# A change to a kernel

A Trainium2 kernel in raw Bass. Each change is traced through the code before it is run; then its result is given, and at the end why.

## The inputs

From the reference program:

~~~python
kernel_name = 'mk_decoder_preln_d2_seqx_r8_2e7b72'
~~~

The reference program's inputs, by name, type and shape:

~~~text
x: float32 [128, 64, 128]
ctx_1024: float32 [128, 64, 128]
mask_BxSxS2_ff0: float32 [128, 64, 64]
L0_attn_Wq: float32 [128, 1024]
L0_attn_Wkv: float32 [128, 128]
L0_attn_Wout: float32 [1024, 128]
L0_attn_bout: float32 [128]
L0_attn_rel_emb: float32 [32, 16]
L0_xattn_Wq: float32 [128, 128]
L0_xattn_bq: float32 [128]
L0_xattn_Wk: float32 [128, 128]
L0_xattn_bk: float32 [128]
L0_xattn_Wv: float32 [128, 128]
L0_xattn_bv: float32 [128]
L0_xattn_Wo: float32 [128, 128]
L0_xattn_bo: float32 [128]
L0_ffn_clip_x: float32 [1]
L0_ffn_clip_down: float32 [1]
L0_ffn_w_gate: float32 [352, 128]
L0_ffn_w_up: float32 [352, 128]
L0_ffn_w_down: float32 [128, 352]
L1_attn_norm1_w: float32 [128]
L1_attn_norm2_w: float32 [128]
L1_attn_g_wq: float32 [128, 128]
L1_attn_g_kv_down: float32 [128, 32]
L1_attn_g_k_up: float32 [32, 32]
L1_attn_g_v_up: float32 [32, 32]
L1_attn_g_wo: float32 [128, 128]
L1_attn_l_wq: float32 [128, 128]
L1_attn_l_wk: float32 [128, 32]
L1_attn_l_wv: float32 [128, 32]
L1_attn_l_wo: float32 [128, 128]
L1_xattn_Wq: float32 [128, 1024]
L1_xattn_bq: float32 [1024]
L1_xattn_Wk: float32 [128, 1024]
L1_xattn_bk: float32 [1024]
L1_xattn_Wv: float32 [128, 1024]
L1_xattn_bv: float32 [1024]
L1_xattn_Wo: float32 [1024, 128]
L1_xattn_bo: float32 [128]
L1_ffn_weight: float32 [128, 128]
L1_ffn_aux_weight1: float32 [128, 128]
L1_ffn_aux_weight2: float32 [128, 128]
L1_ffn_bias: float32 [128]
~~~

## The kernel

This version passes the check below. Parts that the changes do not touch are left out, as marked.

~~~python
from contextlib import ExitStack
import numpy as np
import concourse.bass as bass
from concourse import mybir
F32 = mybir.dt.float32
BF16 = mybir.dt.bfloat16
ALU = mybir.AluOpType
ACT = mybir.ActivationFunctionType
AX = mybir.AxisListType
P = 128
D = 128
S = 64
HEADS = 16
DH = 64
# ... lines 15 to 59 left out
CW = sum(w for _, _, w in CONSTS.values())
def after(eng, sem, t, back=0, per=1):
    if isinstance(t, int) and t - back < 0:
        return
    eng.wait_ge(sem, (t - back + 1) * per)
def gate(k, eng):
    eng.sem_inc(k["gates"], 1)
def landed(eng, sems, t, s, back=0):
    if isinstance(t, int) and t - back < 0:
        return
    eng.wait_ge(sems[s], (t - s - back) * 8 + 16)
def skewed(eng, n, pieces, unroll=2, whole_blocks=False):
    deepest = max(lag for lag, _ in pieces)
    start = min(-(-(deepest + 4) // unroll) * unroll, n)
    def step(u, parity):
        for lag, piece in pieces:
            t = u - lag
            if not isinstance(t, int) or 0 <= t < n:
                piece(t, (parity - lag) % unroll)
    for u in range(start):
        step(u, u % unroll)
    if start < n:
        if whole_blocks:
            eng.addr_align(256, max_nops=0)
        with eng.Fori(start // unroll, n // unroll) as i:
            for m in range(unroll):
                step(i * unroll + m, m)
    for u in range(n, n + deepest):
        step(u, u % unroll)
def tile_of(tensor, t):
    return tensor[:, t * D:(t + 1) * D] if isinstance(t, int) else tensor[:, bass.ds(t * D, D)]
# ... lines 91 to 128 left out
def load_late_weights(k, sp, loaded):
# ... lines 130 to 134 left out
    for to, frm in parts:
        sp.dma_start(to, frm, allow_slow_non_contiguous=True).then_inc(loaded, 16)
    sp.wait_ge(loaded, 16 * len(parts))
def setup(k, res, first):
# ... lines 139 to 141 left out
    k["X"] = sb("x", [P, k["NT"] * D])
    k["H"] = sb("h", [P, k["NT"] * D])
# ... lines 144 to 173 left out
    with ExitStack() as ctx:
# ... lines 175 to 202 left out
        def load(dst, src):
            loads.append((dst, src))
        load(k["constant"][:, :], dr["constants"])
        load(rel[:, :], dr["L0_attn_rel_emb"])
        load(k["a_wq"][:, :], dr["L0_attn_Wq"])
        for c in range(2):
            load(k["a_wkk"][:, c, :], dr["L0_attn_Wkv"][:, 0:DH])
        load(k["a_wv"][:, :], dr["L0_attn_Wkv"][:, DH:2 * DH])
        load(k["a_wo"][:, :, :], dr["L0_attn_Wout"].rearrange("(c p) n -> p c n", p=P))
        load(xwo[:, :, :], dr["L1_xattn_Wo"].rearrange("(c p) n -> p c n", p=P))
        load(k["l_bias"][:, :], dr["L1_ffn_bias"].rearrange("(p a) -> p a", a=1))
        for n, name in enumerate(("L0_attn_bout", "L0_xattn_bo", "L1_xattn_bo")):
            load(rows[0:1, n, :], dr[name].rearrange("(a n) -> a n", a=1))
        for name, dst in (("L0_xattn_Wq", "cwq"), ("L0_xattn_Wk", "cwk"), ("L0_xattn_Wv", "cwv"),
                          ("L0_xattn_Wo", "cwo"), ("L1_ffn_weight", "lw"),
                          ("L1_ffn_aux_weight1", "la1"), ("L1_ffn_aux_weight2", "la2")):
            load(sq[dst][:, :], dr[name])
        for name, dst in (("L0_xattn_bq", k["c_bq"]), ("L0_xattn_bk", k["c_bk"])):
            load(dst[:, :], dr[name].rearrange("(p a) -> p a", a=1))
        load(cbv[:, :], dr["L0_xattn_bv"].rearrange("(p a) -> p a", a=1))
        for n, name in enumerate(("L0_ffn_clip_x", "L0_ffn_clip_down")):
            load(k["f_clip"][:, n:n + 1], dr[name].rearrange("(a n) -> a n", a=1).to_broadcast([P, 1]))
        for n, name in enumerate(("L0_ffn_w_gate", "L0_ffn_w_up")):
            for c, (f0, fn) in enumerate(FCH):
                load(fw[0:fn, 3 * n + c, 0:D], dr[name][f0:f0 + fn, :])
        load(fw[:, 6, :], dr["L0_ffn_w_down"])
        for n, name in enumerate(("L1_attn_norm1_w", "L1_attn_norm2_w")):
            load(nw[:, n:n + 1], dr[name].rearrange("(p a) -> p a", a=1))
        load(raw_s[0][:, 0:D], dr["L1_attn_g_wq"])
        load(kvd[:, :], dr["L1_attn_g_kv_down"])
        load(kvup[:, 0:32], dr["L1_attn_g_k_up"])
        load(kvup[:, 32:64], dr["L1_attn_g_v_up"])
        load(raw_s[1][:, 0:D], dr["L1_attn_l_wq"])
        load(raw_s[1][:, D:D + 32], dr["L1_attn_l_wk"])
        load(raw_s[1][:, D + 32:D + 64], dr["L1_attn_l_wv"])
        for n, name in enumerate(("L1_attn_g_wo", "L1_attn_l_wo")):
            for pair in range(2):
                for q in range(4):
                    load(k["s_wo"][n][pair * 64 + q * 16:pair * 64 + q * 16 + 16, :],
                         dr[name][pair * 64:pair * 64 + 64, :].rearrange("(g r d) c -> r g d c", g=2, d=HD)[q])
        load(xbv[:, :], dr["L1_xattn_bv"].rearrange("(c p) -> p c", p=P))
        with nc.Block() as block:
            @block.sync
            def _(sp):
                sp.dma_start(*loads[0]).then_inc(first_loaded, 16)
                for to, frm in loads[2::2]:
                    sp.dma_start(to, frm, allow_slow_non_contiguous=True).then_inc(loaded, 16)
                for c0 in range(0, k["NT"], 8):
                    n = min(8, k["NT"] - c0)
                    sp.dma_start(k["X"][:, c0 * D:(c0 + n) * D].rearrange("p (t d) -> p t d", d=D),
                                 dr["x"].rearrange("(t p) d -> p t d", p=P)[:, c0:c0 + n, :]).then_inc(x_loaded, 16)
                sp.wait_ge(loaded, 16 * (len(loads) - 2))
                sp.wait_ge(x_loaded, 16 * -(-k["NT"] // 8))
# ... lines 256 to 370 left out
def new_norm(nc, ctx, prefix):
    sb, ps, sem = allocator(nc, ctx, prefix + "n")
    return {"stats": sb("stats", [P, 2, 6]), "mv": sb("mv", [P, 2, 2]), "ve": sb("ve", [P, 2]), "rstd": sb("rstd", [P, 2]),
            "xn": sb("xn", [P, 2, D]), "xT": sb("xT", [P, 2, P]),
            "stats_done": sem("stats"), "mv_done": sem("mean_var"), "ve_done": sem("var_eps"), "rstd_done": sem("rstd"),
            "xn_done": sem("normed"), "xT_psum": sem("xT_psum"), "xT_done": sem("xT")}
# ... lines 377 to 388 left out
def norm_apply(norm, dve, src, t, s):
    after(dve, norm["rstd_done"], t)
    after(dve, norm["xT_psum"], t, 2)
    dve.tensor_scalar(norm["xn"][:, s, :], src, norm["mv"][:, s, 0:1], norm["rstd"][:, s:s + 1],
                      ALU.subtract, ALU.mult).then_inc(norm["xn_done"], 1)
def wide_self_attention(k):
    nc, NT, X = k["nc"], k["NT"], k["X"]
    ident = const(k, "ident")
    scale = float(DH) ** -0.5
    with ExitStack() as ctx:
        sb, ps, sem = allocator(nc, ctx, "sa")
        norm = new_norm(nc, ctx, "sa")
        qT = sb("qT", [P, 2, 8, P])
        kT = sb("kT", [P, 2, P])
        vx = sb("vx", [P, 4, 2, DH])
# ... lines 404 to 407 left out
        pt = sb("pt", [P, 2, 2, 4, 2, S])
# ... lines 409 to 413 left out
        oo = [ps("oo0"), ps("oo1")]
        yy = ps("yy")
        q_psum, q_done, kv_psum, k_done, v_done = sem("q_psum"), sem("q"), sem("kv_psum"), sem("k"), sem("v")
        s_psum, biased, max_done, shifted = sem("scores_psum"), sem("scores"), sem("row_max"), sem("shifted")
        exp_done, sum_done, inv_done, prob_done = sem("exp"), sem("row_sum"), sem("inverse"), sem("probs")
        p_psum, p_done, o_psum, o_done = sem("probsT_psum"), sem("probsT"), sem("outT_psum"), sem("outT")
        y_psum, xb_done, x_done = sem("y_psum"), sem("x_plus_bias"), sem("x")
        with nc.Block() as block:
            @block.tensor
            def _(pe):
                def turn(t, four):
                    s = four % 2
                    after(pe, norm["xn_done"], t)
                    after(pe, k_done, t, 1)
                    after(pe, v_done, t, 1, per=3)
                    pe.transpose(misc[:, 0:P], norm["xn"][:, s, :], ident).then_inc(norm["xT_psum"], 1)
                def key_value(t, four):
                    s = four % 2
                    xT = norm["xT"]
                    after(pe, norm["xT_done"], t)
                    pe.matmul(misc[:, P:2 * P], k["a_wkk"][:, :, :].rearrange("p a b -> p (a b)"), xT[:, s, :], start=True, stop=True)
                    pe.matmul(misc[:, 2 * P:2 * P + DH], xT[:, s, :], k["a_wv"][:, :], start=True, stop=True).then_inc(kv_psum, 1)
                def queries(t, four):
# ... lines 437 to 444 left out
                def scores(t, four):
                    s = four % 2
                    after(pe, q_done, t, per=2)
                    after(pe, k_done, t)
# ... lines 449 to 453 left out
                                last = pe.matmul(qs[e][i, ch * S:(ch + 1) * S], qT[r, s, ch, i], kT[r, s, i], start=True, stop=True)
                    last.then_inc(s_psum, 1)
                def turn_probs(t, four):
                    s = four % 2
                    after(pe, prob_done, t)
                    for e in range(2):
                        after(pe, p_done, t, 1, per=2)
                        for m in range(4):
                            last = pe.transpose(pp[e][:, m * P:(m + 1) * P],
                                                sc[:, s, e, 2 * m:2 * m + 2, :].rearrange("p a b -> p (a b)"), ident)
                        last.then_inc(p_psum, 1)
                def attend(t, four):
                    s = four % 2
                    after(pe, v_done, t, per=3)
                    after(pe, p_done, t, per=2)
                    after(pe, o_done, t, 1, per=2)
                    gate(k, pe)
                    for b in range(2):
                        for u in range(2):
                            for e in range(2):
                                r = slice(u * 64, u * 64 + 64)
                                last = pe.matmul(oo[u][e * 64:e * 64 + 64, :].rearrange("p (m b i) -> p m b i", m=4, b=2)[:, :, b, :],
                                                 vx[r, four, (b + u) % 2, :], pt[r, s, e, :, b, :], start=True, stop=True)
                    last.then_inc(o_psum, 1)
                def output(t, four):
                    s = four % 2
                    after(pe, o_done, t, per=2)
                    after(pe, x_done, t, 1)
# ... lines 482 to 488 stand in the diff
                    s = four % 2
                    after(act, norm["xT_psum"], t)
                    after(act, q_psum, t, 2, per=2)
                    act.activation(norm["xT"][:, s, :], misc[:, 0:P], ACT.Copy).then_inc(norm["xT_done"], 1)
                def key_value(t, four):
                    s = four % 2
                    after(act, kv_psum, t)
                    after(act, s_psum, t, 2)
                    act.activation(kT[:, s, :], misc[:, P:2 * P], ACT.Copy).then_inc(k_done, 1)
                    after(act, o_psum, t, 4)
                    act.activation(vx[:, four, 0, :], misc[:, 2 * P:2 * P + DH], ACT.Copy).then_inc(v_done, 1)
                    for r in range(2):
                        act.activation(vx[r * 64:r * 64 + 64, four, 1, :], misc[64 - r * 64:128 - r * 64, 2 * P:2 * P + DH],
                                       ACT.Copy).then_inc(v_done, 1)
                def queries(t, four):
                    s = four % 2
                    after(act, s_psum, t, 2)
                    for b in range(2):
                        act.wait_ge(q_psum, t * 2 + b + 1)
                        act.activation(qT[:, s, 4 * b:4 * b + 4, :].rearrange("p c i -> p (c i)"), qs[b][:, :], ACT.Copy).then_inc(q_done, 1)
                def exponent(t, four):
                    s = four % 2
                    after(act, shifted, t)
                    act.activation(sc[:, s, :, :, :], sc[:, s, :, :, :], ACT.Exp).then_inc(exp_done, 1)
                def probsT(t, four):
                    s = four % 2
                    after(act, o_psum, t, 2)
                    for e in range(2):
                        act.wait_ge(p_psum, t * 2 + e + 1)
                        act.activation(pt[:, s, e, :, :, :].rearrange("p m b i -> p (m b i)"), pp[e][:, :], ACT.Copy).then_inc(p_done, 1)
                def outT(t, four):
                    s = four % 2
                    after(act, o_psum, t)
# ... lines 522 to 528 stand in the diff
                    norm_measure(k, norm, dve, tile_of(X, t), t, four % 2)
                def apply(t, four):
                    norm_apply(norm, dve, tile_of(X, t), t, four % 2)
                def softmax(t, four):
                    s = four % 2
                    after(dve, s_psum, t)
                    after(dve, p_psum, t, 2, per=2)
                    for e in range(2):
                        dve.scalar_tensor_tensor(out=sc[:, s, e, :, :], in0=qs[e][:, :].rearrange("p (c j) -> p c j", j=S), scalar=scale,
                                                 in1=k["a_bias"][:, e, :, :], op0=ALU.mult, op1=ALU.add).then_inc(biased, 1)
                    v = sc[:, s, :, :, :].rearrange("p e c j -> p (e c) j")
                    after(dve, biased, t, per=2)
                    dve.tensor_reduce(mx[:, s, :], v, AX.X, ALU.max).then_inc(max_done, 1)
                    after(dve, max_done, t)
                    dve.tensor_tensor(v, v, bcast(mx[:, s, :], 2, S), ALU.subtract).then_inc(shifted, 1)
                def sums(t, four):
                    s = four % 2
                    after(dve, exp_done, t)
                    dve.tensor_reduce(sm[:, s, :], sc[:, s, :, :, :].rearrange("p e c j -> p (e c) j"), AX.X, ALU.add).then_inc(sum_done, 1)
                    after(dve, sum_done, t)
                    after(dve, prob_done, t, 2)
                    dve.reciprocal(rs[:, s, :], sm[:, s, :]).then_inc(inv_done, 1)
                def residual(t, four):
                    s = four % 2
                    after(dve, y_psum, t)
                    after(dve, xb_done, t)
                    dve.tensor_tensor(tile_of(X, t), yy[:, 0:D], xb[:, s, :], ALU.add).then_inc(x_done, 1)
                def copy_x(t, four):
                    s = four % 2
                    after(dve, x_done, t, 2)
                    dve.tensor_tensor(xb[:, s, :], tile_of(X, t), k["a_row"][:, :], ALU.add).then_inc(xb_done, 1)
                skewed(dve, NT, [(5, residual), (0, measure), (2, softmax), (0, apply), (4, copy_x), (2, sums)], 4)
            @block.gpsimd
            def _(pool):
# ... lines 563 to 569 left out
                skewed(pool, NT, [(0, rsqrt), (2, normalise)], 4)
def wide_cross_attention(k):
    nc, NT, X = k["nc"], k["NT"], k["X"]
    ident = const(k, "ident")
    scale = float(DH) ** -0.5
    with ExitStack() as ctx:
        sb, ps, sem = allocator(nc, ctx, "xa")
        norm = new_norm(nc, ctx, "xa")
        last = new_norm(nc, ctx, "la")
        th = sb("th", [P, 2, P])
        out = sb("out", [P, 2, D])
        product_psum, tanh_done, back_psum, out_done = sem("product_psum"), sem("tanh"), sem("back_psum"), sem("out")
        stored = [sem(f"stored{s}") for s in range(2)]
        cT = sb("cT", [P, 2, P])
        qT = sb("qT", [P, 2, 8, P])
        kT = sb("kT", [P, 2, 8, P])
        vx = sb("vx", [P, 4, 2, 4, 2, DH])
        sc = sb("sc", [P, 2, 2, 8, S])
        mx = sb("mx", [P, 2, 16])
        sm = sb("sm", [P, 2, 16])
        rs = sb("rs", [P, 2, 16])
        pt = sb("pt", [P, 2, 2, 4, 2, S])
        oT = sb("oT", [P, 2, 2, 4, P])
        xb = sb("xb", [P, 2, D])
        misc = ps("misc")
        qs = [ps("qs0"), ps("qs1")]
        pp = [ps("pp0"), ps("pp1")]
        oo = [ps("oo0"), ps("oo1")]
        yy = ps("yy")
        ctx_in = [sem(f"ctx_in{s}") for s in range(2)]
        q_psum, q_done, k_psum, k_done, v_psum, v_done = sem("q_psum"), sem("q"), sem("k_psum"), sem("k"), sem("v_psum"), sem("v")
        s_psum, max_done, shifted = sem("scores_psum"), sem("row_max"), sem("shifted")
        exp_done, sum_done, inv_done, prob_done = sem("exp"), sem("row_sum"), sem("inverse"), sem("probs")
        p_psum, p_done, o_psum, o_done = sem("probsT_psum"), sem("probsT"), sem("outT_psum"), sem("outT")
        y_psum, xb_done, x_done = sem("y_psum"), sem("x_plus_bias"), sem("x")
        with nc.Block() as block:
            @block.sync
            def _(sp):
                def load(t, s):
                    after(sp, k_psum, t, 2, per=2)
                    after(sp, v_psum, t, 2, per=2)
                    at = slice(t * P, (t + 1) * P) if isinstance(t, int) else bass.ds(t * P, P)
                    sp.dma_start(cT[:, s, :], k["ctxT"][at, :]).then_inc(ctx_in[s], 16)
                def store(t, s):
                    after(sp, out_done, t)
# ... lines 615 to 621 stand in the diff
            def _(pe):
                def turn(t, four):
                    s = four % 2
# ... lines 625 to 661 stand in the diff
                    for b in range(2):
                        after(pe, shifted, t, 1, per=2)
                        for c in range(4):
                            ch = 4 * b + c
                            final = pe.matmul(qs[b][:, c * P:(c + 1) * P], k["x_wq"][:, ch * P:(ch + 1) * P],
                                             norm["xT"][:, s, :], start=True, stop=True)
                        final.then_inc(q_psum, 1)
                def keys(t, four):
# ... lines 670 to 676 stand in the diff
                                             cT[:, s, :], start=True, stop=True)
                        final.then_inc(k_psum, 1)
                def scores(t, four):
                    s = four % 2
                    after(pe, q_done, t, per=2)
                    after(pe, k_done, t, per=2)
                    gate(k, pe)
                    for ch in range(8):
                        for e in range(2):
                            for b in range(2):
                                r, i = slice(e * 64, e * 64 + 64), slice(b * 64, b * 64 + 64)
                                final = pe.matmul(qs[e][i, ch * S:(ch + 1) * S], qT[r, s, ch, i], kT[r, s, ch, i], start=True, stop=True)
                    final.then_inc(s_psum, 1)
# ... lines 690 to 696 stand in the diff
                                                sc[:, s, e, 2 * m:2 * m + 2, :].rearrange("p a b -> p (a b)"), ident)
                        final.then_inc(p_psum, 1)
# ... lines 699 to 705 stand in the diff
                            for u in range(2):
# ... lines 707 to 737 stand in the diff
                    after(act, product_psum, t)
                    after(act, back_psum, t, 2)
# ... lines 740 to 748 stand in the diff
                    act.activation(sc[:, s, :, :, :], sc[:, s, :, :, :], ACT.Exp, scale=scale).then_inc(exp_done, 1)
                def probsT(t, four):
                    s = four % 2
                    after(act, o_psum, t, 2)
                    for e in range(2):
                        act.wait_ge(p_psum, t * 2 + e + 1)
                        act.activation(pt[:, s, e, :, :, :].rearrange("p m b i -> p (m b i)"), pp[e][:, :], ACT.Copy).then_inc(p_done, 1)
                def outT(t, four):
                    s = four % 2
                    after(act, o_psum, t)
# ... lines 759 to 765 stand in the diff
                    norm_measure(k, norm, dve, tile_of(X, t), t, four % 2)
                def apply(t, four):
                    norm_apply(norm, dve, tile_of(X, t), t, four % 2)
                def queries(t, four):
                    s = four % 2
                    after(dve, s_psum, t, 2)
                    for b in range(2):
                        dve.wait_ge(q_psum, t * 2 + b + 1)
                        dve.tensor_tensor(qT[:, s, 4 * b:4 * b + 4, :], qs[b][:, :].rearrange("p (c i) -> p c i", c=4),
                                          bcast(k["x_bq"][:, 4 * b:4 * b + 4], 2, P), ALU.add).then_inc(q_done, 1)
                def keys(t, four):
                    s = four % 2
                    after(dve, s_psum, t, 2)
                    for b in range(2):
                        dve.wait_ge(k_psum, t * 2 + b + 1)
                        dve.tensor_tensor(kT[:, s, 4 * b:4 * b + 4, :], pp[b][:, :].rearrange("p (c i) -> p c i", c=4),
                                          bcast(k["x_bk"][:, 4 * b:4 * b + 4], 2, P), ALU.add).then_inc(k_done, 1)
                def softmax(t, four):
                    s = four % 2
                    after(dve, s_psum, t)
                    for e in range(2):
                        dve.tensor_reduce(mx[:, s, 8 * e:8 * e + 8], qs[e][:, :].rearrange("p (c j) -> p c j", j=S),
                                          AX.X, ALU.max).then_inc(max_done, 1)
                    after(dve, p_psum, t, 2, per=2)
                    for e in range(2):
                        dve.wait_ge(max_done, t * 2 + e + 1)
                        dve.tensor_tensor(sc[:, s, e, :, :], qs[e][:, :].rearrange("p (c j) -> p c j", j=S),
                                          bcast(mx[:, s, 8 * e:8 * e + 8], 2, S), ALU.subtract).then_inc(shifted, 1)
                def sums(t, four):
                    s = four % 2
                    after(dve, exp_done, t)
                    dve.tensor_reduce(sm[:, s, :], sc[:, s, :, :, :].rearrange("p e c j -> p (e c) j"), AX.X, ALU.add).then_inc(sum_done, 1)
                    after(dve, sum_done, t)
                    after(dve, prob_done, t, 2)
                    dve.reciprocal(rs[:, s, :], sm[:, s, :]).then_inc(inv_done, 1)
# ... lines 801 to 807 stand in the diff
                    s = four % 2
                    after(dve, x_done, t, 2)
                    dve.tensor_tensor(xb[:, s, :], tile_of(X, t), k["x_row"][:, :], ALU.add).then_inc(xb_done, 1)
                def measure_last(t, four):
                    after(dve, x_done, t)
                    gate(k, dve)
                    norm_measure(k, last, dve, tile_of(X, t), t, four % 2)
                def apply_last(t, four):
                    norm_apply(last, dve, tile_of(X, t), t, four % 2)
                def finish(t, four):
                    s = four % 2
# ... lines 819 to 826 stand in the diff
                    norm_rsqrt(k, norm, pool, t, four % 2)
                def normalise(t, four):
                    s = four % 2
                    after(pool, inv_done, t)
                    v = sc[:, s, :, :, :].rearrange("p e c j -> p (e c) j")
                    pool.tensor_tensor(v, v, bcast(rs[:, s, :], 2, S), ALU.mult).then_inc(prob_done, 1)
                def rsqrt_last(t, four):
                    norm_rsqrt(k, last, pool, t, four % 2)
                skewed(pool, NT, [(0, rsqrt), (5, rsqrt_last), (2, normalise)], 4)
def narrow_cross_attention(k):
    nc, NT, X = k["nc"], k["NT"], k["X"]
    ident = const(k, "ident")
    quarter = const(k, "head_of_quarter")
    scale = float(HD) ** -0.5
    with ExitStack() as ctx:
        sb, ps, sem = allocator(nc, ctx, "ca")
        norm = new_norm(nc, ctx, "ca")
        cx = sb("cx", [P, 2, D])
        xcT = sb("xcT", [P, 2, 2 * P])
        mask = sb("mask", [P, 2, S])
        qT = sb("qT", [P, 2, P])
        kT = sb("kT", [P, 2, P])
        kz = sb("kz", [P, 2, 4, P])
        vz = sb("vz", [P, 4, 2, 4, 64])
        vo = sb("vo", [P, 2, 32])
        sc = sb("sc", [P, 4, HEADS, S])
        mx = sb("mx", [P, 2, HEADS])
        pt = sb("pt", [P, 2, 8, P])
# ... lines 855 to 866 left out
        xT_psum, xT_done, qkv_psum, q_done, k_done, kz_done = (sem("xcT_psum"), sem("xcT"), sem("qkv_psum"), sem("q"),
                                                               sem("k"), sem("k_blocks"))
        v_done, s_psum, biased, max_done, shifted = (sem("v"), sem("scores_psum"), sem("scores"), sem("row_max"), sem("shifted"))
        exp_done, p_psum, p_done, a_psum, inv_done, o_done = (sem("exp"), sem("probsT_psum"), sem("probsT"),
                                                              sem("outT_psum"), sem("inverse"), sem("outT"))
        y_psum, xb_done, x_done, off_done = sem("y_psum"), sem("x_plus_bias"), sem("x"), sem("offset")
        with nc.Block() as block:
            @block.sync
            def _(sp):
                def load(t, s):
                    at = slice(t * P, (t + 1) * P) if isinstance(t, int) else bass.ds(t * P, P)
                    after(sp, xT_psum, t, 2)
                    sp.dma_start(cx[:, s, :], k["dram"]["ctx_1024"][at, :]).then_inc(ctx_in[s], 16)
                    after(sp, biased, t, 2, per=2)
                    sp.dma_start(mask[:, s, :], k["dram"]["mask"][at, :]).then_inc(mask_in[s], 16)
                def keep(t, s):
                    at = slice(t * P, (t + 1) * P) if isinstance(t, int) else bass.ds(t * P, P)
                    after(sp, xT_done, t)
                    sp.dma_start(k["ctxT"][at, :], xcT[:, s, P:2 * P]).then_inc(kept[s], 16)
                skewed(sp, NT, [(2, keep), (0, load)])
                for s in range(2):
                    sp.wait_ge(kept[s], 16 * len(range(s, NT, 2)))
            @block.tensor
            def _(pe):
                def turn(t, four):
# ... lines 892 to 894 left out
                    after(pe, xT_done, t, 1)
                    after(pe, x_done, t, 7)
                    pe.transpose(m1[:, 0:P], norm["xn"][:, s, :], ident).then_inc(norm["xT_psum"], 1)
                    pe.transpose(m1[:, P:2 * P], cx[:, s, :], ident).then_inc(xT_psum, 1)
                def project(t, four):
                    s = four % 2
                    after(pe, xT_done, t)
                    after(pe, q_done, t, 1)
                    after(pe, k_done, t, 1)
                    after(pe, v_done, t, 1, per=4)
# ... lines 905 to 907 left out
                def scores(t, four):
# ... lines 909 to 919 left out
                def attend(t, four):
                    s = four % 2
                    after(pe, v_done, t, per=4)
                    after(pe, p_done, t, per=2)
                    after(pe, o_done, t, 1)
                    pe.wait_ge(biased, min(t + 4, NT) * 2 if isinstance(t, int) else (t + 4) * 2)
                    gate(k, pe)
                    for b in range(2):
                        for q in range(2):
                            for c in range(4):
                                i = slice(b * 64, b * 64 + 64)
                                pe.matmul(num[c * 32:c * 32 + 32, i], vz[:, four, b, c, q * 16:q * 16 + 32], pt[:, s, 2 * c + q, i],
                                          start=(q == 0), stop=(q == 1))
                    for q in range(2):
                        for c in range(4):
                            last = pe.matmul(den[c * 32:c * 32 + 32, :], vo[:, q, :], pt[:, s, 2 * c + q, :],
                                             start=(q == 0), stop=(q == 1))
                    last.then_inc(a_psum, 1)
                def turn_probs(t, four):
                    after(pe, exp_done, t)
                    for b in range(2):
                        after(pe, p_done, t, 1, per=2)
# ... lines 942 to 946 left out
                def output(t, four):
                    s = four % 2
                    after(pe, o_done, t)
                    after(pe, x_done, t, 1)
                    pe.wait_ge(xT_done, min(t + 7, NT) if isinstance(t, int) else t + 7)
# ... lines 952 to 954 left out
                skewed(pe, NT, [(3, scores), (2, project), (1, turn), (6, attend), (5, turn_probs), (7, output)], 4)
            @block.scalar
            def _(act):
                def turned(t, four):
                    s = four % 2
                    after(act, xT_psum, t)
                    after(act, qkv_psum, t, 2)
                    landed(act, kept, t, s, 2)
                    act.activation(xcT[:, s, :], m1[:, 0:2 * P], ACT.Copy).then_inc(xT_done, 1)
                def queries_keys(t, four):
# ... lines 965 to 967 left out
                    act.activation(kT[:, s, :], m2[:, P:2 * P], ACT.Identity, bias=k["c_bk"][:, 0:1]).then_inc(k_done, 1)
                    after(act, s_psum, t, 2)
                    act.activation(qT[:, s, :], m2[:, 0:P], ACT.Identity, bias=k["c_bq"][:, 0:1], scale=scale).then_inc(q_done, 1)
                def values(t, four):
                    after(act, a_psum, t, 4)
                    for r in range(2):
                        for b in range(2):
                            act.activation(vz[r * 64:r * 64 + 64, four, b, :, :].rearrange("p c (q w) -> p (c q) w", q=2)[:, :, r * HD:r * HD + HD],
                                           m2[b * 64:b * 64 + 64, 2 * P:3 * P].rearrange("p (n e d) -> p n e d", e=2, d=HD)[:, :, r, :],
                                           ACT.Copy).then_inc(v_done, 1)
                def exponent(t, four):
                    after(act, shifted, t)
                    act.activation(sc[:, four, :, :], sc[:, four, :, :], ACT.Exp).then_inc(exp_done, 1)
                def probsT(t, four):
                    s = four % 2
                    after(act, a_psum, t, 2)
                    for b in range(2):
                        act.wait_ge(p_psum, t * 2 + b + 1)
                        act.activation(pt[:, s, 4 * b:4 * b + 4, :].rearrange("p a b -> p (a b)"), pp[b][:, :], ACT.Copy).then_inc(p_done, 1)
                def apply(t, four):
                    s = four % 2
                    after(act, off_done, t)
                    after(act, norm["xT_psum"], t, 2)
# ... lines 991 to 994 left out
                skewed(act, NT, [(2, queries_keys), (1, turned), (2, values), (4, exponent), (5, probsT), (0, apply)], 4)
            @block.vector
            def _(dve):
                def measure(t, four):
# ... lines 999 to 1005 left out
                def softmax(t, four):
# ... lines 1007 to 1024 left out
                def residual(t, four):
# ... lines 1026 to 1028 left out
                    dve.tensor_tensor(tile_of(X, t), m1[:, 2 * P:3 * P], xb[:, s, :], ALU.add).then_inc(x_done, 1)
# ... lines 1030 to 1036 left out
                skewed(dve, NT, [(8, residual), (0, measure), (3, softmax), (6, normalise), (0, offset)], 4)
            @block.gpsimd
            def _(pool):
# ... lines 1040 to 1045 left out
                def blocks(t, four):
                    s = four % 2
                    after(pool, k_done, t)
                    after(pool, s_psum, t, 2)
                    pool.tensor_tensor(kz[:, s, :, :], bcast(kT[:, s, :], 1, 4), bcast(quarter, 2, P), ALU.mult).then_inc(kz_done, 1)
                def copy_x(t, four):
                    after(pool, x_done, t, 2)
                    pool.tensor_tensor(xb[:, four % 2, :], tile_of(X, t), k["c_row"][:, :], ALU.add).then_inc(xb_done, 1)
                skewed(pool, NT, [(4, shift), (0, rsqrt), (2, blocks), (6, copy_x)], 4)
def ffn(k):
    nc, NT, X, H = k["nc"], k["NT"], k["X"], k["H"]
    ident = const(k, "ident")
    NG = NT // GROUP
    GW = GROUP * P
    with ExitStack() as ctx:
        sb, ps, sem = allocator(nc, ctx, "ff")
        HT = sb("hidden", [P, 3, NT * P])
# ... lines 1063 to 1089 left out
        with nc.Block() as block:
            @block.scalar
            def _(act):
                act.activation(sig[:, :], k["f_clip"][:, :], ACT.Exp, scale=-1.0).then_inc(e_done, 1)
                act.activation(identb[:, :], ident, ACT.Copy)
                def apply(g, s):
# ... lines 1096 to 1099 left out
                skewed(act, NG, [(2, apply)], 4)
            @block.vector
            def _(dve):
# ... lines 1103 to 1116 left out
                def largest(g, s):
                    after(dve, normed, g, per=GROUP)
                    cols = slice(g * GW, (g + 1) * GW) if isinstance(g, int) else bass.ds(g * GW, GW)
                    to = xmax[:, g:g + 1] if isinstance(g, int) else xmax[:, bass.ds(g, 1)]
                    dve.tensor_reduce(to, H[:, cols], AX.X, ALU.max, apply_absolute_value=True).then_inc(top_done, 1)
                skewed(dve, NG, [(2, offsets), (0, statistics), (4, largest), (0, mean_variance)], 4)
# ... lines 1123 to 1130 left out
            def _(pool):
# ... lines 1132 to 1138 left out
                skewed(pool, NG, [(0, rsqrt)], 4)
                pool.wait_ge(top_done, NG + 1)
                pool.partition_all_reduce(alltop[:, 0:1], top[:, 0:1], P, bass.bass_isa.ReduceOp.max).then_inc(all_done, 1)
        with ExitStack() as c2:
# ... lines 1143 to 1150 left out
            r1, r2, q_done, t_psum, t_done = sem2("rounded"), sem2("clipped"), sem2("quantised"), sem2("xT_psum"), sem2("xT")
            g_psum, u_psum, s_done, h_done = sem2("gate_psum"), sem2("up_psum"), sem2("silu"), sem2("hidden")
            top2, all2 = sem2("top"), sem2("all_top")
            def group_of(tensor, g):
                return tensor[:, g * GW:(g + 1) * GW] if isinstance(g, int) else tensor[:, bass.ds(g * GW, GW)]
            with nc.Block() as block:
                @block.vector
                def _(dve):
# ... lines 1159 to 1162 left out
                    def hidden(c):
                        f0, fn = FCH[c]
                        def piece(g, s):
                            dve.wait_ge(u_psum, g * 3 + c + 1)
                            dve.wait_ge(s_done, g * 3 + c + 1)
                            cols = slice(g * GW, (g + 1) * GW) if isinstance(g, int) else bass.ds(g * GW, GW)
# ... lines 1169 to 1171 left out
                    def largest(g, s):
                        cols = slice(g * GW, (g + 1) * GW) if isinstance(g, int) else bass.ds(g * GW, GW)
                        at = slice(g, g + 1) if isinstance(g, int) else bass.ds(g, 1)
# ... lines 1175 to 1177 left out
                    skewed(dve, NG, [(5, hidden(0)), (2, integers), (5, hidden(1)), (5, hidden(2)), (6, largest)], 4)
# ... lines 1179 to 1184 left out
                def _(pool):
# ... lines 1186 to 1189 left out
                    skewed(pool, NG, [(1, clipped)], 4)
# ... lines 1191 to 1193 left out
                def _(pe):
                    def turn(g, s):
# ... lines 1196 to 1207 left out
                    skewed(pe, NG, [(3, turn), (4, products)], 4)
                @block.scalar
                def _(act):
                    def scaled(g, s):
                        after(act, q_done, g, 4)
                        act.activation(xr[:, s, :], group_of(H, g), ACT.Copy, bias=MAGIC, scale=sinv[:, 0:1]).then_inc(r1, 1)
                    def turned(g, s):
                        after(act, t_psum, g)
                        after(act, u_psum, g, 2, per=3)
                        act.activation(xqT[:, s % 2, :], tp[s % 2][:, 0:GW], ACT.Copy).then_inc(t_done, 1)
# ... lines 1218 to 1222 left out
                    skewed(act, NG, [(3, turned), (0, scaled), (4, silu)], 4)
        with ExitStack() as c3:
# ... lines 1225 to 1229 left out
            r1, r2, q_done, y_psum, scaled, x_done = sem3("clip_high"), sem3("rounded"), sem3("quantised"), sem3("y_psum"), sem3("scaled"), sem3("x")
            with nc.Block() as block:
                @block.vector
                def _(dve):
                    def clip_high(g, s):
                        cols = slice(g * GW, (g + 1) * GW) if isinstance(g, int) else bass.ds(g * GW, GW)
# ... lines 1236 to 1247 left out
                    def residual_x(g, s):
                        after(dve, scaled, g)
                        dve.tensor_tensor(group_of(X, g), group_of(X, g), yt[:, s, :], ALU.add).then_inc(x_done, 1)
                    skewed(dve, NG, [(0, clip_high), (3, scale_down), (0, clip_low), (3, residual_x)])
                @block.scalar
                def _(act):
                    def integers(g, s):
                        after(act, r2, g, per=3)
                        after(act, y_psum, g, 2)
                        for c, (f0, fn) in enumerate(FCH):
                            act.activation(hq[0:fn, s, c, :], hr[0:fn, s, c, :], ACT.Copy, bias=-MAGIC).then_inc(q_done, 1)
                    skewed(act, NG, [(1, integers)])
                @block.tensor
                def _(pe):
# ... lines 1262 to 1269 left out
                    skewed(pe, NG, [(2, down)])
def narrow_self_attention(k, local):
    nc, NT, X, H = k["nc"], k["NT"], k["X"], k["H"]
# ... lines 1273 to 1279 left out
    with ExitStack() as ctx:
# ... lines 1281 to 1302 left out
        names = ("stats", "mean_var", "var_eps", "rms_var_eps", "rstd", "hidden", "rms_stats", "rms_mean_var", "mean_square", "rms_ve",
                 "rms", "normed", "hT_psum", "hT", "qkv_psum", "cos", "sin", "rotated", "squared", "qk_ms", "qk_mse", "qk_r",
                 "qkn", "v", "qkT_psum", "qT", "k_blocks", "scores_psum", "exp", "av_psum", "inverse", "out",
                 "outT_psum", "outT", "y_psum", "hsum", "x", "zeroed", "masked", "ones")
        sg = {n: sem(n) for n in names}
        late_loaded = sem("late_weights")
        with nc.Block() as block:
            if not local:
                @block.sync
                def _(sp):
                    load_late_weights(k, sp, late_loaded)
            @block.tensor
            def _(pe):
                def turn(t, four):
# ... lines 1317 to 1335 left out
                def scores(t, four):
# ... lines 1337 to 1346 left out
                def attend(t, four):
# ... lines 1348 to 1361 left out
                def output(t, four):
                    s = four % 2
                    after(pe, sg["outT"], t)
# ... lines 1365 to 1367 left out
                skewed(pe, NT, [(4, turn_queries_keys), (6, turn_out), (2, project), (5, attend), (6, output), (1, turn), (4, scores)], 4)
            @block.scalar
            def _(act):
                def turned(t, four):
# ... lines 1372 to 1374 left out
                    act.activation(hT[:, s, :], misc[:, 0:P], ACT.Copy).then_inc(sg["hT"], 1)
                def values(t, four):
# ... lines 1377 to 1379 left out
                    for b in range(2):
                        for e in range(2):
                            act.activation(vz[e * 64:e * 64 + 64, four, :, b, e, 0:HD],
                                           qkv[b * 64:b * 64 + 64, D + 32:D + 64].rearrange("p (n e d) -> p n e d", n=2, e=2)[:, :, e, :],
                                           ACT.Copy).then_inc(sg["v"], 1)
                def queriesT(t, four):
# ... lines 1386 to 1388 left out
                    act.activation(qT[0:32, s, :, :, :].rearrange("p b r i -> p r b i"),
                                   tq[0:32, :].rearrange("p (r b i) -> p r b i", r=4, b=2), ACT.Copy).then_inc(sg["qT"], 1)
                def key_blocks(t, four):
# ... lines 1392 to 1394 left out
                    for g in range(KVG):
                        act.activation(kz[0:32, s, :, g, :], tk[0:32, 0:P].rearrange("p (b j) -> p b j", b=2), ACT.Copy,
                                       scale=groups[0:32, g:g + 1]).then_inc(sg["k_blocks"], 1)
                def exponent(t, four):
# ... lines 1399 to 1404 left out
                def outT(t, four):
                    s = four % 2
                    after(act, sg["outT_psum"], t)
                    act.activation(oT[:, s, :], yy[:, 0:P], ACT.Copy).then_inc(sg["outT"], 1)
                act.wait_ge(sg["ones"], 2)
                skewed(act, NT, [(4, queriesT), (6, outT), (4, key_blocks), (2, values), (1, turned), (4, exponent)], 4)
            @block.vector
            def _(dve):
# ... lines 1413 to 1507 left out
                def residual(t, four):
# ... lines 1509 to 1529 left out
                if local:
                    skewed(dve, NT, [(4, qk_apply), (7, residual), (0, rms_measure), (1, rms_apply), (7, residual_x), (0, rms_mean),
                                     (2, rotate), (0, rms_square), (2, rotate_sum), (0, rms_epsilon), (2, qk_measure),
                                     (5, invert_sums), (2, qk_sum), (5, divide), (2, qk_epsilon)], 4)
                else:
                    skewed(dve, NT, [(4, qk_apply), (7, residual), (0, hidden), (1, normed_hidden), (1, hidden_itself),
# ... lines 1536 to 1538 left out
            def _(pool):
# ... lines 1540 to 1556 left out
                skewed(pool, NT, [(0, rms_rsqrt if local else rsqrt), (2, qk_rsqrt)], 4)
def build(nc, dram, tiles):
    k = {"nc": nc, "dram": dram, "NT": tiles}
# ... lines 1560 to 1592 left out
~~~

## The check

Each version is built for the chip and then run in the instruction-level simulator with its race detector on. The run must end, and the outputs must be finite and agree with the reference within bounds. A version can fail by a data race, a semaphore race, a deadlock, NaN or inf, wrong values, a read of memory that it has not written, or a refusal by the build. The simulator fills memory that was never written with NaN and refuses most reads of bytes that still belong to an earlier tile. The race detector takes semaphore waits and drains, with what follows from them, as order. Queue order serves between TensorE's matmuls and transposes, except in the row-tile case below; on another engine it does not order a compute instruction's write after an earlier compute instruction's read, whatever the distance. It also counts as data races, when nothing orders them, two engines on one PSUM bank and 32-partition quadrant, reads included; two matmuls from different row tiles of one tiling mode into one bank and quadrant; and two Pool instructions in which different Q7 cores both read or both write the same 16 partitions, the cores being counted from each operand's start partition. A wait on an engine's compute instruction covers its earlier compute instructions. Most reads of SBUF or PSUM bytes last written under another tensor's name are refused, padding included.

## Change 1, to the kernel above

~~~diff
--- before.py
+++ after.py
@@ -482,7 +482,7 @@
                     for n in range(8):
                         last = pe.matmul(yy[:, 0:D], oT[:, s, n % 2, n // 2, :], k["a_wo"][:, n, :], start=(n == 0), stop=(n == 7))
                     last.then_inc(y_psum, 1)
-                skewed(pe, NT, [(4, attend), (2, scores), (1, turn), (3, turn_probs), (1, key_value), (1, queries), (4, output)], 4)
+                skewed(pe, NT, [(2, scores), (4, attend), (1, key_value), (1, queries), (3, turn_probs), (4, output), (0, turn)], 4)
             @block.scalar
             def _(act):
                 def turned(t, four):
@@ -522,7 +522,7 @@
                     after(act, y_psum, t, 2)
                     for u in range(2):
                         act.activation(oT[:, s, u, :, :].rearrange("p m i -> p (m i)"), oo[u][:, :], ACT.Copy).then_inc(o_done, 1)
-                skewed(act, NT, [(1, turned), (4, outT), (1, key_value), (1, queries), (2, exponent), (3, probsT)], 4)
+                skewed(act, NT, [(4, outT), (1, key_value), (1, queries), (2, exponent), (3, probsT), (0, turned)], 4)
             @block.vector
             def _(dve):
                 def measure(t, four):
@@ -615,7 +615,7 @@
                     to = k["dram"]["out"]
                     to = to[t * P:(t + 1) * P, :] if isinstance(t, int) else to[bass.ds(t * P, P), :]
                     sp.dma_start(to, out[:, s, :]).then_inc(stored[s], 16)
-                skewed(sp, NT, [(0, load), (10, store)])
+                skewed(sp, NT, [(0, load), (8, store)])
                 for s in range(2):
                     sp.wait_ge(stored[s], 16 * len(range(s, NT, 2)))
             @block.tensor
@@ -625,37 +625,35 @@
                     after(pe, norm["xn_done"], t)
                     after(pe, norm["xT_done"], t, 1)
                     after(pe, last["xT_done"], t, 6)
-                    after(pe, tanh_done, t, 7)
+                    after(pe, tanh_done, t, 6)
                     pe.transpose(misc[:, 0:P], norm["xn"][:, s, :], ident).then_inc(norm["xT_psum"], 1)
                 def turn_last(t, four):
                     s = four % 2
                     after(pe, last["xn_done"], t)
                     after(pe, last["xT_done"], t, 1)
-                    after(pe, tanh_done, t, 2)
+                    after(pe, tanh_done, t, 1)
+                    pe.wait_ge(norm["xT_done"], min(t + 5, NT) if isinstance(t, int) else t + 5)
                     pe.transpose(misc[:, 2 * P:3 * P], last["xn"][:, s, :], ident).then_inc(last["xT_psum"], 1)
                 def product(t, four):
                     s = four % 2
                     after(pe, last["xT_done"], t)
                     after(pe, tanh_done, t, 1)
+                    pe.wait_ge(norm["xT_done"], min(t + 6, NT) if isinstance(t, int) else t + 6)
                     pe.matmul(misc[:, 3 * P:4 * P], k["l_w"][:, :], last["xT"][:, s, :], start=True, stop=True).then_inc(product_psum, 1)
                 def turn_back(t, four):
                     s = four % 2
                     after(pe, tanh_done, t)
                     after(pe, out_done, t, 1)
-                    pe.wait_ge(x_done, min(t + 5, NT) if isinstance(t, int) else t + 5)
+                    pe.wait_ge(x_done, min(t + 2, NT) if isinstance(t, int) else t + 2)
                     pe.transpose(yy[:, 2 * P:3 * P], th[:, s, :], ident).then_inc(back_psum, 1)
                 def values(t, four):
                     s = four % 2
                     landed(pe, ctx_in, t, s)
                     after(pe, o_done, t, 3, per=2)
-                    after(pe, v_done, t, 1, per=2)
                     wv = k["x_wv"][:, :].rearrange("p (m u c) -> p m u c", m=4, u=2)
-                    for order in range(2):
-                        for r in range(2):
-                            b = (r + order) % 2
-                            final = pe.matmul(oo[order][r * 64:r * 64 + 64, :].rearrange("p (m c) -> p m c", m=4),
-                                             cT[:, s, b * 64:b * 64 + 64], wv[:, :, r, :], start=True, stop=True)
-                        final.then_inc(v_psum, 1)
+                    for u in range(2):
+                        pe.matmul(oo[u][:, :].rearrange("p (m c) -> p m c", m=4), cT[:, s, :], wv[:, :, u, :],
+                                  start=True, stop=True).then_inc(v_psum, 1)
                 def queries(t, four):
                     s = four % 2
                     after(pe, norm["xT_done"], t)
@@ -670,7 +668,7 @@
                     s = four % 2
                     landed(pe, ctx_in, t, s)
                     for b in range(2):
-                        after(pe, p_done, t, 2, per=2)
+                        after(pe, p_done, t, 3, per=2)
                         for c in range(4):
                             ch = 4 * b + c
                             final = pe.matmul(pp[b][:, c * P:(c + 1) * P], k["x_wk"][:, ch * P:(ch + 1) * P],
@@ -690,7 +688,7 @@
                 def turn_probs(t, four):
                     s = four % 2
                     after(pe, prob_done, t)
-                    pe.wait_ge(k_done, 2 * (min(t + 2, NT) if isinstance(t, int) else t + 2))
+                    pe.wait_ge(k_done, 2 * (min(t + 3, NT) if isinstance(t, int) else t + 3))
                     for e in range(2):
                         for m in range(4):
                             final = pe.transpose(pp[e][:, m * P:(m + 1) * P],
@@ -699,7 +697,7 @@
                 def attend(t, four):
                     s = four % 2
                     after(pe, p_done, t, per=2)
-                    pe.wait_ge(v_done, 2 * (min(t + 3, NT) if isinstance(t, int) else t + 3))
+                    pe.wait_ge(v_done, 4 * (min(t + 3, NT) if isinstance(t, int) else t + 3))
                     gate(k, pe)
                     for m in range(4):
                         for b in range(2):
@@ -707,31 +705,30 @@
                                 for e in range(2):
                                     r = slice(u * 64, u * 64 + 64)
                                     final = pe.matmul(oo[u][e * 64:e * 64 + 64, (2 * m + b) * S:(2 * m + b + 1) * S],
-                                                     vx[r, four, (b + u) % 2, m, e, :], pt[r, s, e, m, b, :], start=True, stop=True)
+                                                     vx[r, four, b, m, e, :], pt[r, s, e, m, b, :], start=True, stop=True)
                     final.then_inc(o_psum, 1)
                 def output(t, four):
                     s = four % 2
                     after(pe, o_done, t, per=2)
                     after(pe, x_done, t, 1)
-                    after(pe, out_done, t, 6)
+                    after(pe, out_done, t, 3)
                     for n in range(8):
                         final = pe.matmul(yy[:, 0:D], oT[:, s, n % 2, n // 2, :], k["x_wo"][:, n, :], start=(n == 0), stop=(n == 7))
                     final.then_inc(y_psum, 1)
-                skewed(pe, NT, [(2, scores), (1, turn), (6, turn_last), (7, product), (3, turn_probs), (1, values), (1, queries), (3, attend),
-                                (1, keys), (3, output), (8, turn_back)], 4, whole_blocks=True)
+                skewed(pe, NT, [(2, scores), (4, attend), (6, product), (1, keys), (1, values), (1, queries), (3, turn_probs), (4, output),
+                                (6, turn_back), (5, turn_last), (0, turn)], 4, whole_blocks=True)
             @block.scalar
             def _(act):
                 def turned(t, four):
                     s = four % 2
                     after(act, norm["xT_psum"], t)
-                    after(act, last["xT_psum"], t, 5)
-                    after(act, product_psum, t, 6)
                     after(act, q_psum, t, 2, per=2)
                     act.activation(norm["xT"][:, s, :], misc[:, 0:P], ACT.Copy).then_inc(norm["xT_done"], 1)
                 def turned_last(t, four):
                     s = four % 2
                     after(act, last["xT_psum"], t)
-                    after(act, product_psum, t, 1)
+                    act.wait_ge(norm["xT_psum"], min(t + 6, NT) if isinstance(t, int) else t + 6)
+                    after(act, product_psum, t, 2)
                     act.activation(last["xT"][:, s, :], misc[:, 2 * P:3 * P], ACT.Copy).then_inc(last["xT_done"], 1)
                 def tanh(t, four):
                     s = four % 2
@@ -740,9 +737,11 @@
                     act.activation(th[:, s, :], misc[:, 3 * P:4 * P], ACT.Tanh, bias=k["l_bias"][:, 0:1]).then_inc(tanh_done, 1)
                 def values(t, four):
                     after(act, o_psum, t, 4)
-                    for order in range(2):
-                        act.wait_ge(v_psum, t * 2 + order + 1)
-                        act.activation(vx[:, four, order, :, :, :].rearrange("p m e d -> p (m e d)"), oo[order][:, :], ACT.Copy).then_inc(v_done, 1)
+                    for u in range(2):
+                        act.wait_ge(v_psum, t * 2 + u + 1)
+                        for b in range(2):
+                            act.activation(vx[u * 64:u * 64 + 64, four, b, :, :, :].rearrange("p m e d -> p (m e d)"),
+                                           oo[u][b * 64:b * 64 + 64, :], ACT.Copy).then_inc(v_done, 1)
                 def exponent(t, four):
                     s = four % 2
                     after(act, shifted, t, per=2)
@@ -759,7 +758,7 @@
                     after(act, y_psum, t, 2)
                     for u in range(2):
                         act.activation(oT[:, s, u, :, :].rearrange("p m i -> p (m i)"), oo[u][:, :], ACT.Copy).then_inc(o_done, 1)
-                skewed(act, NT, [(1, turned), (6, turned_last), (7, tanh), (3, probsT), (1, values), (2, exponent), (3, outT)], 4)
+                skewed(act, NT, [(4, outT), (6, tanh), (2, exponent), (1, values), (3, probsT), (0, turned), (5, turned_last)], 4)
             @block.vector
             def _(dve):
                 def measure(t, four):
@@ -801,7 +800,7 @@
                 def residual(t, four):
                     s = four % 2
                     after(dve, y_psum, t)
-                    after(dve, back_psum, t, 5)
+                    after(dve, back_psum, t, 2)
                     after(dve, xb_done, t)
                     dve.tensor_tensor(tile_of(X, t), yy[:, 0:D], xb[:, s, :], ALU.add).then_inc(x_done, 1)
                 def copy_x(t, four):
@@ -819,8 +818,8 @@
                     after(dve, back_psum, t)
                     landed(dve, stored, t, s, 2)
                     dve.tensor_tensor(out[:, s, :], yy[:, 2 * P:3 * P], tile_of(X, t), ALU.add).then_inc(out_done, 1)
-                skewed(dve, NT, [(4, residual), (9, finish), (2, softmax), (0, measure), (5, measure_last), (3, copy_x), (2, sums),
-                                 (1, queries), (0, apply), (5, apply_last), (1, keys)], 4)
+                skewed(dve, NT, [(5, residual), (7, finish), (2, softmax), (0, measure), (5, measure_last), (1, keys), (2, sums),
+                                 (1, queries), (0, apply), (5, apply_last), (4, copy_x)], 4)
             @block.gpsimd
             def _(pool):
                 def rsqrt(t, four):
~~~

### Trace

1. The hunks, in order.
 - Self-attention PE: new order and lags, `turn` 1→0.
 - Self-attention ACT: `turned` 1→0, `outT` first.
 - SP: `store` lag 10→8.
 - Cross PE waits: `turn`, `turn_last`, `product` (bank `misc`); `turn_back`, `output` (bank `yy`); `keys`, `turn_probs` (banks `pp`); `attend`, `values` (banks `oo`).
 - `values` becomes two full matmuls, and its wait on `v_done` is removed. `vx` is indexed by `b`, and `v_done` rises 4 per tile.
 - Cross PE list reordered.
 - ACT `turned`, `turned_last`, `values` and the ACT list.
 - DVE `residual` wait and the DVE list.

2. Self-attention, bank `misc`. At step u PE runs `key_value(u-1)` and later `turn(u)`. `turn` has `after(pe, k_done, t, 1)` and `after(pe, v_done, t, 1, per=3)`, so ACT's reads of tile u-1 precede the transpose. `key_value` waits for `xT_done` of its tile, hence for ACT's read of columns 0:P. Closed for tile 0 too, where there is nothing to wait for.

3. Self-attention, can it deadlock? PE step u needs:
 - `q_done` u-2 and `p_done` u-4, both from ACT step u-1;
 - `o_done` u-4, ACT step u, first piece, fed by `attend(u-4)` just issued;
 - `x_done` u-5, DVE step u, first piece, fed by PE step u-1;
 - `xn_done` u, DVE step u, after `softmax(u-2)`, which needs `scores(u-2)`, first on PE.
 No cycle among the printed waits. The body of `queries` is partly left out, but it still follows `scores` as before.

4. Cross, bank `misc`. PE order at step u: `product(u-6)`, `turn_last(u-5)`, `turn(u)`. ACT order: `tanh(u-6)`, `turned(u)`, `turned_last(u-5)`.
 - `product(0)` at step 6 waits `norm["xT_done"]` ≥ 6 and last `xT_done` of tile 0: all earlier reads are over.
 - `turn_last(0)` at step 5 waits for count 5. In general it also waits `tanh_done` of u-6, so the tanh read is over.
 - Could `turned_last(0)` read while `turn(5)` writes? ACT waits `norm["xT_psum"]` ≥ min(0+6, NT), which is `turn(5)` itself.
 - The next write, `product(u-5)`, waits for both reads.
 In the tail the counts stop at NT. The bank holds.

5. Cross, bank `yy`. Step 6: `output(2)` waits `x_done` of 1; `turn_back(0)` waits `x_done` ≥ 2. `residual(2)` could meet `turn_back(0)`, but `after(dve, back_psum, t, 2)` makes it wait for that transpose. `output(3)` at step 7 waits `x_done` of 2 and `out_done` of 0. At a middle step u the same lines give u-5, u-7 and u-6. Ordered.

6. Cross, banks `pp`. PE runs `keys(u-1)`, then `turn_probs(u-3)`. `keys` waits `p_done` of t-3 = u-4, the last transposed probabilities read. Is DVE's read of `keys(u-2)` over? In the same step `scores(u-2)` ran earlier with `after(pe, k_done, t, per=2)`. At step 2 this gives `k_done` of tile 0 before `keys(1)`. `turn_probs(0)` waits `k_done` ≥ 6, which covers `keys(2)`. This startup is sound.

7. New `values` and `attend` data. `oo[u]` holds [128 tokens, 4×128] = 512 fp32, one bank. ACT copies tokens b*64..b*64+64 into `vx[u*64..., four, b]`; `attend` reads `vx[r, four, b, m, e]` with r from u. The old index (b+u)%2 named the same token block. Row tile u goes with bank `oo[u]`, so no two row tiles share a bank. Start partitions are 0 and 64, operands fp32. Values agree.

8. Order on banks `oo`. Writers on PE are `attend(u-4)` then `values(u-1)`; readers on ACT are `outT(u-4)` and `values(u-1)`.
 - Middle step u: `attend(u-4)` waits `v_done` ≥ 4*(u-1), so values of tile u-2 are copied. `values(u-1)` then waits `o_done` of u-4. Both reads are covered.
 - At steps 1, 2 and 3 there is no `attend`, since t = u-4 is negative. What then orders `values(1)` after ACT's copy of `values(0)`?

9. Step 2 by hand. PE issues `scores(0)`, then `keys(1)`, then `values(1)`.
 - `values(1)` has `landed(pe, ctx_in, t, s)` and `after(pe, o_done, t, 3, per=2)`; with t - back = -2 the latter returns without a wait. The removed `after(pe, v_done, t, 1, per=2)` was the wait here.
 - `ctx_in` for tile 1 comes from `load(1)`, whose waits on tile -1 vanish.
 - `scores(0)` waits `q_done` and `k_done` of tile 0, both DVE, at DVE step 1. There `keys(0)` and `queries(0)` wait only on PE counts, and no `sums` has run; nothing came from ACT's `values(0)`.
 - `keys(1)` waits `p_done` of -2: nothing.
 - Earlier PE waits on ACT: `queries(0)` waits `norm["xT_done"]` of 0, and `turn(1)` at step 1 also waits for tile 0. ACT does `turned(0)` at its step 0, before its `values(0)` at step 1, so neither wait covers the copies.
 - `queries(1)` waits for `turned(1)`, which follows ACT `values(0)`, but PE issues it after `values(1)`.
 So the PE write of `oo[0]` and `oo[1]` for tile 1 is ordered by no chain after ACT's four copies for tile 0.

10. Step 3: `values(2)` against ACT `values(1)`. `scores(1)` waits `q_done` of 1, whose DVE predecessor `sums(0)` needs `exp_done` of 0. ACT's `exponent(0)` at step 2 precedes its `values(1)`, so that chain stops short. `o_done` of -1 is skipped. Unordered again. `gate` only increments and orders nothing for PE.

11. Deadlock in the cross part, briefly. `output(u-4)` needs `residual(u-5)` and `finish(u-7)`, fed by PE step u-1 and by SP's `store(u-9)` at its step u-1. `turned_last(u-5)` needs `turn(u)`, which needs `apply(u)`, ahead of `apply_last` on DVE. No cycle is seen, and lag 8 for `store` follows `finish` at lag 7.

12. Weighing. Banks `misc`, `yy` and `pp` are guarded from the first trip, but `oo` relies on `attend` to carry the wait for `v_done`, and `attend` is absent until step 4. The PE write of `values(1)` and ACT's read of `values(0)` share both banks and all quadrants. The PSUM page says engines must be kept apart by bank and quadrant. The detector needs only the missing order, not an overlap in time. The forecast is a data race in the first tiles of the cross-attention.

Verdict before the run: it fails with a data race (chance of passing: 7 in 100).

### Result

The version failed with a data race.

~~~text
PsumBankConflict: PSUM bank conflict (core 0): PE WRITE(xa_oo0) and the earlier Activation READ(xa_oo0) both use PSUM bank 5, partitions 0-31, and nothing orders them: the earlier instruction is Activation instruction #3360 and engine PE is only synchronized with Activation instructions through #3359.
Prior Instruction I-13507 : ACT Activation wait:S[xa_v_psum]>=1 out=[dt.float32@xa_vx_set:[[4096, 64], [1, 512]]] in=[dt.float32@xa_oo0_set:[[512, 64], [1, 512]], 0, 1, 0] func=ActivationFunctionType.Copy  update:S[xa_v]++1
Current Instruction I-11381 :  PE Matmult wait:S[xa_ctx_in1]>=16 out=[dt.float32@xa_oo0_set:[[512, 128], [1, 512]]] in=[dt.float32@late_x_wv_set:[[1024, 128], [256, 4], [1, 128]], dt.float32@xa_cT_set+128:[[256, 128], [1, 128]]] start_tensor_calc=True stop_tensor_calc=True tile_size=(128, 128) tile_position=(0, 0)  update:S[xa_v_psum]++1
~~~

## Trying a fix

Step 9 found this fault. Activation #3360, waiting `xa_v_psum` >= 1, is the first copy of tile 0 from `xa_oo0`; the `ctx_in1` matmul is `values(1)`, and PE is synchronized only through #3359. Step 10 repeats it at `values(2)`. The removed wait must return, counted four per tile.

~~~diff
--- before.py
+++ after.py
@@ -651,4 +651,5 @@
                     landed(pe, ctx_in, t, s)
                     after(pe, o_done, t, 3, per=2)
+                    after(pe, v_done, t, 1, per=4)
                     wv = k["x_wv"][:, :].rearrange("p (m u c) -> p m u c", m=4, u=2)
                     for u in range(2):
~~~

`values(1)` now waits for `v_done` >= 4 and `values(2)` for 8, so all four copies of the preceding tile are over. Those copies need only PE work already issued. From step 4 the count equals that of `attend`, so no new cycle arises. The banks `misc`, `yy` and `pp` hold when recounted, tail included. What remains is a fault later in the kernel that this race hid, or one in left-out lines. Chance of passing: 90 in 100.

The patched version passed the check.

The pass confirms that the returned wait orders PE `values` behind ACT's copies in the first trips, and that nothing hidden by the race fails the check; the patched version was not run on a chip. The patch cures the fault. It gives up one line of the change, the removal of the `v_done` wait. From step 4 `attend` already waits for the same count.

## Why change 1 failed

The deciding rule is the check's: two engines on one PSUM bank and 32-partition quadrant need an order. Before the change `after(pe, v_done, t, 1, per=2)` gave it, matching two copies a tile; the `v_done` wait in `attend` takes over only from step 4.

A chip is exposed too (not run): the Trainium skill's PSUM page says the hardware does not arbitrate such a collision, raises an error and returns wrong read data, and the matmul could also overwrite values not yet copied.

The trace in hindsight. Step 9 decided it, by following the PE waits on ACT before `values(1)` through `scores(0)`, `keys(1)` and `values(1)` itself.

Recounted, these hold: `attend` waits 4*(u-1), covering tiles up to u-2 (step 8); `turn_probs(0)` waits 6 (step 6); `turned_last(0)` waits 6, which is `turn(5)` (step 4); `store(u-9)` falls at step u-1 (step 11).

Step 10's gap, `values(2)` against ACT `values(1)`, is the same fault one tile later; the failing run did not reach it, and the patched version closes it with a wait for 8. Step 3 leaned on the partly left-out body of `queries`. The pass of the patched version settles the deadlock doubts of steps 3 and 11 for the simulator.

To carry over. When a change to a skewed pipeline removes a wait because a later stage's wait seems to cover it, trace the first trips where that stage has not started and where `after` with a larger `back` returns without waiting.
